# R-GCN edge gather and scatter: gather offsets read straight from the resident index table, and ring slots released by the scatter matmuls

A Trainium2 kernel in raw Bass, reviewed for correctness before it was run.

## The reference

~~~python
import numpy as np
import jax
import jax.numpy as jnp
def _softmax(x, axis=-1):
    return jax.nn.softmax(x, axis=axis)
def _gelu(x):
    return jax.nn.gelu(x, approximate=True)
def _silu(x):
    return jax.nn.silu(x)
def _sigmoid(x):
    return jax.nn.sigmoid(x)
def _layernorm(x, axis=-1, eps=1e-05):
    m = jnp.mean(x, axis=axis, keepdims=True)
    v = jnp.var(x, axis=axis, keepdims=True)
    return (x - m) / jnp.sqrt(v + eps)
def _scatter_add(tgt, idx, src, axis=0):
    return tgt.at[idx].add(src)
def _segment_sum(src, seg, n):
    return jax.ops.segment_sum(src, seg, n)
kernel_name = 'mk_gps_d1_gnn_r8_b07dec'
def setup_inputs(seed: int=0):
    np.random.seed(seed)
    _w = jnp.asarray
    def _rec_inputs():
        import jax
        import jax.numpy as jnp
        _gk = jax.random.key(seed)
        x = -0.0003713 + 1 * jax.random.normal(jax.random.fold_in(_gk, 1), (6250, 256), jnp.float32)
        _s = jax.random.randint(jax.random.fold_in(_gk, 2), (100000,), 0, 6250, jnp.int32)
        _d = jax.random.randint(jax.random.fold_in(_gk, 3), (100000,), 0, 6250, jnp.int32)
        _loop = jnp.arange(6250, dtype=jnp.int32)
        src = jnp.concatenate([_s, _d, _loop])
        dst = jnp.concatenate([_d, _s, _loop])
        _o = jnp.argsort(dst, stable=True)
        src = src[_o]
        dst = dst[_o]
        edge_type_8 = jax.random.randint(jax.random.fold_in(_gk, 12), (206250,), 0, 8, jnp.int32)
        return (x, src, dst, edge_type_8)
    x, src, dst, edge_type_8 = _rec_inputs()
    def _L0_gnn_setup():
        import jax, jax.numpy as jnp
        import numpy as np
        N_NODES = 6250
        N_EDGES = 37500
        N_REL = 8
        D = 256
        N_LAYERS = 3
        def _rgcn_layer(x, W, root, bias, src, dst, seg):
            agg = jax.ops.segment_sum(x[src], seg, num_segments=N_REL * N_NODES)
            agg = agg.reshape(N_REL, N_NODES, -1)
            return jnp.einsum('rnd,rde->ne', agg, W) + x @ root + bias
        key = jax.random.key(seed)
        k1, k2, k3, k4, k5 = jax.random.split(key, 5)
        x = jax.random.normal(k1, (N_NODES, D), dtype=jnp.float32)
        scale = 1.0 / np.sqrt(D)
        weights = jax.random.normal(k2, (N_LAYERS, N_REL, D, D), dtype=jnp.float32) * scale
        roots = jax.random.normal(k3, (N_LAYERS, D, D), dtype=jnp.float32) * scale
        biases = jnp.zeros((N_LAYERS, D), dtype=jnp.float32)
        edge_index = jax.random.randint(k4, (2, N_EDGES), 0, N_NODES, dtype=jnp.int64)
        edge_type = jax.random.randint(k5, (N_EDGES,), 0, N_REL, dtype=jnp.int64)
        return {'x': x, 'weights': weights, 'roots': roots, 'biases': biases, 'edge_index': edge_index, 'edge_type': edge_type}
    _L0_gnn_all = _L0_gnn_setup()
    _L0_gnn_in = {k: v for k, v in _L0_gnn_all.items() if k in ('weights', 'roots', 'biases')}
    del _L0_gnn_all
    def _L0_mix_setup():
        import jax, jax.numpy as jnp
        import numpy as np
        B, N, C = (8, 1024, 256)
        HEADS, DH, KR = (8, 32, 4)
        INNER = HEADS * DH
        FF = 4 * C
        EPS = 1e-05
        def layernorm(x, g, b):
            mu = jnp.mean(x, axis=-1, keepdims=True)
            var = jnp.mean((x - mu) ** 2, axis=-1, keepdims=True)
            return (x - mu) * jax.lax.rsqrt(var + EPS) * g + b
        key = jax.random.key(seed)
        ks = jax.random.split(key, 16)
        s = 0.02
        return {'x': jax.random.normal(ks[0], (B, N, C), jnp.float32), 'ln1_g': jnp.ones((C,), jnp.float32), 'ln1_b': jnp.zeros((C,), jnp.float32), 'Wx': jax.random.normal(ks[1], (C, INNER), jnp.float32) * s, 'bx': jnp.zeros((INNER,), jnp.float32), 'Wq': jax.random.normal(ks[2], (DH, KR), jnp.float32) * s, 'Wk': jax.random.normal(ks[3], (DH, KR), jnp.float32) * s, 'Wv': jax.random.normal(ks[4], (DH, DH), jnp.float32) * s, 'Wo': jax.random.normal(ks[5], (INNER, C), jnp.float32) * s, 'bo': jnp.zeros((C,), jnp.float32), 'ln2_g': jnp.ones((C,), jnp.float32), 'ln2_b': jnp.zeros((C,), jnp.float32), 'W1': jax.random.normal(ks[6], (C, FF), jnp.float32) * s, 'b1': jnp.zeros((FF,), jnp.float32), 'W2': jax.random.normal(ks[7], (FF, C), jnp.float32) * s, 'b2': jnp.zeros((C,), jnp.float32)}
    _L0_mix_all = _L0_mix_setup()
    _L0_mix_in = {k: v for k, v in _L0_mix_all.items() if k in ('ln1_g', 'ln1_b', 'Wx', 'bx', 'Wq', 'Wk', 'Wv', 'Wo', 'bo', 'ln2_g', 'ln2_b', 'W1', 'b1', 'W2', 'b2')}
    del _L0_mix_all
    def _L0_ffn_setup():
        import jax, jax.numpy as jnp
        import numpy as np
        NUM_EXPERTS = 8
        TOP_K = 2
        B, S, D = (8, 1024, 256)
        def _moe(tokens, router_w, w1, b1, w2, b2):
            N = tokens.shape[0]
            E = router_w.shape[0]
            logits = tokens.astype(jnp.float32) @ router_w.astype(jnp.float32).T
            probs = jax.nn.softmax(logits, axis=-1)
            rw, re = jax.lax.top_k(probs, TOP_K)
            if TOP_K > 1:
                rw = rw / jnp.maximum(rw.sum(-1, keepdims=True), 1e-12)
            rw = rw.astype(tokens.dtype)
            combine = jnp.zeros((N, E), tokens.dtype).at[jnp.arange(N)[:, None], re].set(rw)
            out = tokens
            for e in range(E):
                h = jax.nn.gelu(tokens @ w1[e] + b1[e], approximate=False)
                y = h @ w2[e] + b2[e]
                out = out + combine[:, e:e + 1] * y
            return out
        key = jax.random.key(seed)
        ks = jax.random.split(key, 4)
        scale = 1.0 / np.sqrt(D).astype(np.float32)
        return {'input_embeddings': jax.random.normal(ks[0], (B, S, D), jnp.float32), 'router_w': jax.random.normal(ks[1], (NUM_EXPERTS, D), jnp.float32) * scale, 'w1': jax.random.normal(ks[2], (NUM_EXPERTS, D, D), jnp.float32) * scale, 'b1': jnp.zeros((NUM_EXPERTS, D), jnp.float32), 'w2': jax.random.normal(ks[3], (NUM_EXPERTS, D, D), jnp.float32) * scale, 'b2': jnp.zeros((NUM_EXPERTS, D), jnp.float32)}
    _L0_ffn_all = _L0_ffn_setup()
    _L0_ffn_in = {k: v for k, v in _L0_ffn_all.items() if k in ('router_w', 'w1', 'b1', 'w2', 'b2')}
    del _L0_ffn_all
    return {'x': x, 'src': src, 'dst': dst, 'edge_type_8': edge_type_8, 'L0_gnn_weights': _L0_gnn_in['weights'], 'L0_gnn_roots': _L0_gnn_in['roots'], 'L0_gnn_biases': _L0_gnn_in['biases'], 'L0_mix_ln1_g': _L0_mix_in['ln1_g'], 'L0_mix_ln1_b': _L0_mix_in['ln1_b'], 'L0_mix_Wx': _L0_mix_in['Wx'], 'L0_mix_bx': _L0_mix_in['bx'], 'L0_mix_Wq': _L0_mix_in['Wq'], 'L0_mix_Wk': _L0_mix_in['Wk'], 'L0_mix_Wv': _L0_mix_in['Wv'], 'L0_mix_Wo': _L0_mix_in['Wo'], 'L0_mix_bo': _L0_mix_in['bo'], 'L0_mix_ln2_g': _L0_mix_in['ln2_g'], 'L0_mix_ln2_b': _L0_mix_in['ln2_b'], 'L0_mix_W1': _L0_mix_in['W1'], 'L0_mix_b1': _L0_mix_in['b1'], 'L0_mix_W2': _L0_mix_in['W2'], 'L0_mix_b2': _L0_mix_in['b2'], 'L0_ffn_router_w': _L0_ffn_in['router_w'], 'L0_ffn_w1': _L0_ffn_in['w1'], 'L0_ffn_b1': _L0_ffn_in['b1'], 'L0_ffn_w2': _L0_ffn_in['w2'], 'L0_ffn_b2': _L0_ffn_in['b2']}
def reference(x, src, dst, edge_type_8, L0_gnn_weights, L0_gnn_roots, L0_gnn_biases, L0_mix_ln1_g, L0_mix_ln1_b, L0_mix_Wx, L0_mix_bx, L0_mix_Wq, L0_mix_Wk, L0_mix_Wv, L0_mix_Wo, L0_mix_bo, L0_mix_ln2_g, L0_mix_ln2_b, L0_mix_W1, L0_mix_b1, L0_mix_W2, L0_mix_b2, L0_ffn_router_w, L0_ffn_w1, L0_ffn_b1, L0_ffn_w2, L0_ffn_b2):
    import jax
    import jax.numpy as jnp
    def _L0_gnn_ref(x, weights, roots, biases, edge_index, edge_type):
        import jax, jax.numpy as jnp
        import numpy as np
        N_NODES = 6250
        N_EDGES = 37500
        N_REL = 8
        D = 256
        N_LAYERS = 3
        def _rgcn_layer(x, W, root, bias, src, dst, seg):
            agg = jax.ops.segment_sum(x[src], seg, num_segments=N_REL * N_NODES)
            agg = agg.reshape(N_REL, N_NODES, -1)
            return jnp.einsum('rnd,rde->ne', agg, W) + x @ root + bias
        src, dst = (edge_index[0], edge_index[1])
        seg = edge_type * N_NODES + dst
        h = x
        for l in range(N_LAYERS - 1):
            h = jax.nn.relu(_rgcn_layer(h, weights[l], roots[l], biases[l], src, dst, seg))
        h = jax.nn.sigmoid(_rgcn_layer(h, weights[-1], roots[-1], biases[-1], src, dst, seg))
        return h
    def _L0_mix_ref(x, ln1_g, ln1_b, Wx, bx, Wq, Wk, Wv, Wo, bo, ln2_g, ln2_b, W1, b1, W2, b2):
        import jax, jax.numpy as jnp
        import numpy as np
        B, N, C = (8, 1024, 256)
        HEADS, DH, KR = (8, 32, 4)
        INNER = HEADS * DH
        FF = 4 * C
        EPS = 1e-05
        def layernorm(x, g, b):
            mu = jnp.mean(x, axis=-1, keepdims=True)
            var = jnp.mean((x - mu) ** 2, axis=-1, keepdims=True)
            return (x - mu) * jax.lax.rsqrt(var + EPS) * g + b
        b, n, c = x.shape
        h = layernorm(x, ln1_g, ln1_b)
        xm = h @ Wx + bx
        xm = xm.reshape(b, n, HEADS, DH).transpose(0, 2, 1, 3)
        q = jax.nn.softmax(xm @ Wq, axis=-1)
        k = jax.nn.softmax(xm @ Wk, axis=-2)
        v = xm @ Wv
        kv = jnp.einsum('bhnr,bhnd->bhrd', k, v)
        qkv = jnp.einsum('bhnr,bhrd->bhnd', q, kv)
        attn = qkv.transpose(0, 2, 1, 3).reshape(b, n, INNER) @ Wo + bo
        fx = attn + x
        h2 = layernorm(fx, ln2_g, ln2_b)
        m = jax.nn.gelu(h2 @ W1 + b1, approximate=False) @ W2 + b2
        return m + fx
    def _L0_ffn_ref(input_embeddings, router_w, w1, b1, w2, b2):
        import jax, jax.numpy as jnp
        import numpy as np
        NUM_EXPERTS = 8
        TOP_K = 2
        B, S, D = (8, 1024, 256)
        def _moe(tokens, router_w, w1, b1, w2, b2):
            N = tokens.shape[0]
            E = router_w.shape[0]
            logits = tokens.astype(jnp.float32) @ router_w.astype(jnp.float32).T
            probs = jax.nn.softmax(logits, axis=-1)
            rw, re = jax.lax.top_k(probs, TOP_K)
            if TOP_K > 1:
                rw = rw / jnp.maximum(rw.sum(-1, keepdims=True), 1e-12)
            rw = rw.astype(tokens.dtype)
            combine = jnp.zeros((N, E), tokens.dtype).at[jnp.arange(N)[:, None], re].set(rw)
            out = tokens
            for e in range(E):
                h = jax.nn.gelu(tokens @ w1[e] + b1[e], approximate=False)
                y = h @ w2[e] + b2[e]
                out = out + combine[:, e:e + 1] * y
            return out
        b, s, d = input_embeddings.shape
        tokens = input_embeddings.reshape(b * s, d)
        return _moe(tokens, router_w, w1, b1, w2, b2).reshape(b, s, d)
    edge_index = jnp.stack([src, dst])
    xn = _layernorm(x, axis=-1)
    x = x + _L0_gnn_ref(xn, L0_gnn_weights, L0_gnn_roots, L0_gnn_biases, edge_index, edge_type_8) + _L0_mix_ref(xn[None], L0_mix_ln1_g, L0_mix_ln1_b, L0_mix_Wx, L0_mix_bx, L0_mix_Wq, L0_mix_Wk, L0_mix_Wv, L0_mix_Wo, L0_mix_bo, L0_mix_ln2_g, L0_mix_ln2_b, L0_mix_W1, L0_mix_b1, L0_mix_W2, L0_mix_b2)[0]
    x = x + _L0_ffn_ref(_layernorm(x, axis=-1)[None], L0_ffn_router_w, L0_ffn_w1, L0_ffn_b1, L0_ffn_w2, L0_ffn_b2)[0]
    return x
_drawn_inputs = setup_inputs
def setup_inputs(seed=0):
    import zlib
    import numpy as np
    out = dict(_drawn_inputs(seed))
    spreads = {'L0_gnn_biases': (0.0, 0.763),
     'L0_mix_ln1_g': (1.0, 0.6),
     'L0_mix_ln1_b': (0.0, 0.8),
     'L0_mix_bx': (0.0, 0.8),
     'L0_mix_bo': (0.0, 0.567),
     'L0_mix_ln2_g': (1.0, 0.6),
     'L0_mix_ln2_b': (0.0, 2.0),
     'L0_mix_b1': (0.0, 1.262),
     'L0_mix_b2': (0.0, 0.527),
     'L0_ffn_b1': (0.0, 0.499),
     'L0_ffn_b2': (0.0, 0.335)}
    factors = {'L0_mix_Wx': 8.0, 'L0_mix_Wq': 8.0, 'L0_mix_Wk': 8.0, 'L0_mix_Wv': 8.0, 'L0_mix_Wo': 8.0}
    for name, (base, spread) in spreads.items():
        noise = np.random.default_rng([zlib.crc32(name.encode()), seed]).standard_normal(out[name].shape)
        drawn = base * np.exp(spread * noise) if base else spread * noise
        out[name] = jnp.asarray(drawn.astype(out[name].dtype))
    for name, factor in factors.items():
        out[name] = (out[name] * factor).astype(out[name].dtype)
    return out
~~~

## The kernel before

This version passed the check below.

Parts that the change does not touch are left out, as marked.

~~~python
import numpy as np
import concourse.bass as bass
from concourse import mybir
from concourse.alu_op_type import AluOpType as ALU
from contextlib import ExitStack
FP32 = mybir.dt.float32
I32 = mybir.dt.int32
U32 = mybir.dt.uint32
ACT = mybir.ActivationFunctionType
AX = mybir.AxisListType
EPS = 1e-5
WIN = 125
WIN_A = 112
TILE = 128
TILES = 2
RING = 13
UNIT = 2
GROUP_A = 7
def gps_program(nc, t):
    nodes, D = t["x"].shape
    edges = t["src"].shape[0]
    R = t["L0_gnn_weights"].shape[1]
    ROWS = R + 1
    K = D // 128
    NW = nodes // WIN
    assert nodes % WIN == 0 and NW % 2 == 0
    body_edges = TILE * TILES * RING
    BODIES = -(-edges // body_edges)
    CHUNKS = BODIES * RING
    while CHUNKS % UNIT:
        BODIES += 1
        CHUNKS += RING
    UNITS = CHUNKS // UNIT
    NT = CHUNKS * TILES
    TB = -(-NT // 128)
    full_tiles = edges // TILE
    rest = edges - full_tiles * TILE
    full_blocks = full_tiles // 128
    last_rows = full_tiles - full_blocks * 128
    H, DH = 8, 32
    KR = t["L0_mix_Wq"].shape[1]
    HK = H * KR
    FF = t["L0_mix_W1"].shape[1]
    FJ = FF // 128
    E = t["L0_ffn_w1"].shape[0]
    PADDED = 1 << 20
    QK = 4 * KR
    BDW = 2 * QK + 128
    table = [nc.dram_tensor(f"table{l}", [nodes * ROWS, D], FP32).ap() for l in range(3)]
    table_nodes = [a.rearrange("(n r) d -> n (r d)", r=ROWS) for a in table]
    xn_dram = nc.dram_tensor("xn_scratch", [nodes, D], FP32).ap()
    res_dram = nc.dram_tensor("res_scratch", [nodes, D], FP32).ap()
    tile_ends_dram = nc.dram_tensor("tile_ends", [2, TB * 128], FP32).ap()
    with ExitStack() as ctx:
        ctx.enter_context(nc.allow_non_contiguous_dma(reason="a few vectors go to a feature a partition"))
        def sb(name, shape, dt=FP32):
            return ctx.enter_context(nc.sbuf_tensor(name, shape, dt))
        def sem(name):
            return ctx.enter_context(nc.semaphore(name))
        ident = sb("ident", [128, 128])
        iota_win = sb("iota_win", [128, WIN])
        win_base = sb("win_base", [128, NW])
        neg_half = sb("neg_half", [WIN, 1])
        zero_col = sb("zero_col", [128, 1])
        act_warm = sb("act_warm", [128, 1])
        ones_row = sb("ones_row", [HK, WIN])
        head_mask = sb("head_mask", [HK, D])
        iota_e = sb("iota_e", [WIN, E])
        gather_idx = sb("gather_idx", [128, TB * 128], I32)
        targets = sb("targets", [128, TB * 128])
        idx_now = sb("idx_now", [128, RING * TILES], U32)
        ring = sb("ring", [128, RING * TILES * D])
        onehot = [sb(f"onehot{i}", [128, TILES, WIN]) for i in range(UNIT)]
        nodes_now = sb("nodes_now", [128, WIN])
        W = sb("W", [128, K, ROWS * D])
        bias_bc = sb("bias_bc", [WIN, 3, D])
        y_stage = [sb(f"y_stage{i}", [WIN, ROWS * D]) for i in range(2)]
        x_in = [sb(f"x_in{i}", [WIN, D]) for i in range(2)]
        xn_in = [sb(f"xn_in{i}", [WIN, D]) for i in range(2)]
        base_in = [sb(f"base_in{i}", [WIN, D]) for i in range(2)]
        hT = [sb(f"hT{i}", [128, K, WIN]) for i in range(2)]
        h_win = sb("h_win", [WIN, D])
        xhat = sb("xhat", [WIN, D])
        xhatT = sb("xhatT", [128, K, WIN])
        xmT = sb("xmT", [128, K, WIN])
        stats = sb("stats", [WIN, 6])
        mv = sb("mv", [WIN, 2])
        rstd = sb("rstd", [WIN, 1])
        ln1_scale = sb("ln1_scale", [WIN, NW])
        ln1_shift = sb("ln1_shift", [WIN, NW])
        Wx = sb("Wx", [128, K, D])
        Wo = sb("Wo", [128, K, D])
# ... lines 93 to 102 left out
        VW = D + 1
# ... lines 104 to 124 left out
        GB = FJ // K
# ... lines 126 to 128 left out
        top8 = sb("top8", [WIN, 8])
        top8_idx = sb("top8_idx", [WIN, 8], U32)
        top_idx = sb("top_idx", [WIN, 2])
        probs = sb("probs", [WIN, E])
# ... lines 133 to 136 left out
        NB_INTS = NW + 3
# ... lines 138 to 140 left out
        PREP = TB * 128
# ... lines 142 to 147 left out
        SP_ = max(n for n in range(1, 129) if edges % n == 0)
        ordC = edges // SP_
        assert 3 * ordC <= RING * TILES * D
        order_a = ring[:, 0:ordC].bitcast(I32)
        order_b = ring[:, ordC:2 * ordC].bitcast(I32)
# ... lines 153 to 157 left out
        assert 5 * PREP + 2 * NT + UNITS <= big_cols
        ends_row = sb("ends_row", [128, 2, TB])
        thresholds = sb("thresholds", [NW, 1])
        def ps(name, shape):
            return ctx.enter_context(nc.psum_tensor(name, shape, FP32))
# ... lines 163 to 174 left out
        prep_tr = sem("prep_tr")
        prep_ev = sem("prep_ev")
        ends_stored = sem("ends_stored")
        ends_loaded = sem("ends_loaded")
        bounds_tr = sem("bounds_tr")
        bounds_done = sem("bounds_done")
        W_loaded = sem("W_loaded")
        gnn_bias_loaded = sem("gnn_bias_loaded")
        mix_loaded = sem("mix_loaded")
        moe_loaded = sem("moe_loaded")
        x_loaded = [sem(f"x_loaded{i}") for i in range(2)]
        xn_loaded = [sem(f"xn_loaded{i}") for i in range(2)]
        base_loaded = [sem(f"base_loaded{i}") for i in range(2)]
        var_ready = sem("var_ready")
        rstd_ready = sem("rstd_ready")
        router_chain = sem("router_chain")
        b2_taken = sem("b2_taken")
        dve_chain = sem("dve_chain")
        xn_ready = sem("xn_ready")
        ln1_ready = sem("ln1_ready")
        xn_stored = [sem(f"xn_stored{i}") for i in range(2)]
        tr_done = sem("tr_done")
        hT_ready = sem("hT_ready")
        y_done = sem("y_done")
        y_evac_act = sem("y_evac_act")
        y_evac_dve = sem("y_evac_dve")
        table_stored = [sem(f"table_stored{i}") for i in range(2)]
        idx_loaded = [sem("idx_loaded_a"), sem("idx_loaded_b")]
        gathered = [sem(f"gathered{s}") for s in range(RING)]
        chunks_ready = sem("chunks_ready")
        slots_free = sem("slots_free")
        onehot_ready = sem("onehot_ready")
        nodes_set = sem("nodes_set")
        onehot_used = sem("onehot_used")
        out_done = sem("out_done")
        h_ready = sem("h_ready")
        xhat_ready = sem("xhat_ready")
        mixT_done = sem("mixT_done")
        xhatT_ready = sem("xhatT_ready")
        xm_done = sem("xm_done")
        xmT_ready = sem("xmT_ready")
        qkv_done = sem("qkv_done")
        qk_copied = sem("qk_copied")
        v_copied = sem("v_copied")
        mid_dve = sem("mid_dve")
        mid_ops = sem("mid_ops")
        mid_act = sem("mid_act")
        mid_pe = sem("mid_pe")
        q_ready = sem("q_ready")
# ... lines 224 to 252 left out
        EDGE_DMAS = (3 if full_blocks else 2) * 3 + 3
        N_MIX = 4 + 5 * K + FJ + 2 + 4 * 3 + 2 * E + 1
        def apart(eng):
            eng.sem_inc(waits_apart, 1)
        def stored_before(phase, turn):
            return turn * 32 + phase * 32 * (NW // 2)
        S_CHAIN, P2_CHAIN, P3_CHAIN, R_CHAIN = 4, 15, 13, 9
        block = ctx.enter_context(nc.Block())
        def read_int(eng, at, top):
            ap = bounds[0:1, bass.ds(at, 1)] if not isinstance(at, int) else bounds[0:1, at:at + 1]
            return eng.value_load(ap, min_val=0, max_val=top)
        LAST_TOP = (UNITS - 1) * NW
        def windows(eng, body, tail):
# ... lines 266 to 271 left out
        ORDER = (1, 0, 4, 2, 3)
        BANK = (0, 1, 2, 0, 1)
        @block.sync
        def _(sp):
            sp.wait_ge(prep_zeroed, 1)
            for name, dst in (("src", prep_i), ("edge_type_8", prep_t), ("dst", prep_d)):
                a = t[name]
                v = dst[:, 0:TB * 128].rearrange("p (b f) -> p b f", f=128)
                if full_blocks:
                    sp.dma_start(v[:, 0:full_blocks, :], a[0:full_blocks * 128 * TILE]
                                 .rearrange("(b p f) -> p b f", p=128, f=TILE)).then_inc(edges_loaded, 16)
                sp.dma_start(v[0:last_rows, full_blocks, :],
                             a[full_blocks * 128 * TILE:full_tiles * TILE]
                             .rearrange("(p f) -> p f", f=TILE)).then_inc(edges_loaded, 16)
                sp.dma_start(v[last_rows:last_rows + 1, full_blocks, 0:rest],
                             a[full_tiles * TILE:edges].rearrange("(p f) -> p f", p=1)).then_inc(edges_loaded, 16)
            a = t["dst"]
            sp.dma_start(order_a[0:SP_, :], a.rearrange("(p f) -> p f", p=SP_)).then_inc(edges_loaded, 16)
            sp.dma_start(order_b[0:SP_ - 1, :], a[1:1 + (SP_ - 1) * ordC]
                         .rearrange("(p f) -> p f", p=SP_ - 1)).then_inc(edges_loaded, 16)
            sp.dma_start(order_b[SP_ - 1:SP_, 0:ordC - 1], a[1 + (SP_ - 1) * ordC:edges]
                         .rearrange("(p f) -> p f", p=1)).then_inc(edges_loaded, 16)
            sp.wait_ge(ends_stored, 1)
            for i in range(2):
                sp.dma_start(tile_ends_dram[i, :].rearrange("(b p) -> p b", p=128),
                             ends_row[:, i, :]).then_inc(ends_stored, 16)
            sp.wait_ge(ends_stored, 1 + 32)
            sp.dma_start(ends_bc[:, :, :], tile_ends_dram[:, 0:NT].unsqueeze(0)
                         .broadcast_to([NW, 2, NT])).then_inc(ends_loaded, 16)
            sp.wait_ge(prep_ev, 2 * TB)
            groups = ((0, GROUP_A), (GROUP_A, RING))
            for g, (s0, s1) in enumerate(groups):
                sp.dma_start(idx_now[:, s0 * TILES:s1 * TILES],
                             gather_idx[:, s0 * TILES:s1 * TILES].bitcast(U32)).then_inc(idx_loaded[g], 16)
            sp.wait_ge(bounds_done, 1)
            passes = read_int(sp, NW, NW)
            turns = sp.snap(passes * (BODIES * 3))
            with sp.Fori(0, turns) as turn:
                nxt = sp.snap(((turn + 1) % BODIES) * (RING * TILES))
                for g, (s0, s1) in enumerate(groups):
                    for s in range(s0, s1):
                        sp.wait_ge(gathered[s], (turn + 1) * (16 * TILES))
                        sp.sem_inc(chunks_ready, 1)
                    sp.dma_start(idx_now[:, s0 * TILES:s1 * TILES],
                                 gather_idx[:, bass.ds(nxt + s0 * TILES, (s1 - s0) * TILES)]
                                 .bitcast(U32)).then_inc(idx_loaded[g], 16)
            sp.wait_ge(idx_loaded[0], turns * 16 + 16)
            sp.wait_ge(idx_loaded[1], turns * 16 + 16)
            apart(sp)
        @block.gpsimd
        def _(pool):
            lo = full_blocks * 128
            nc.gpsimd.memset(prep_i[:, lo:TB * 128], 0)
            nc.gpsimd.memset(prep_t[:, lo:TB * 128], 0)
            nc.gpsimd.memset(order_b[:, ordC - 1:ordC], PADDED)
            nc.gpsimd.memset(prep_d[:, lo:TB * 128], PADDED).then_inc(prep_zeroed, 1)
            nc.gpsimd.memset(ident[:], 1.0).then_inc(consts_made, 1)
            pool.wait_ge(consts_made, 1)
            nc.gpsimd.affine_select(out=ident[:], in_=ident[:], compare_op=ALU.is_equal, fill=0.0,
                                    base=0, pattern=[[-1, 128]], channel_multiplier=1).then_inc(consts_made, 1)
            nc.gpsimd.iota(iota_win[:, :], pattern=[[1, WIN]], base=0, channel_multiplier=0,
                           allow_small_or_imprecise_dtypes=True)
            nc.gpsimd.iota(win_base[:, :], pattern=[[WIN, NW]], base=0, channel_multiplier=0,
                           allow_small_or_imprecise_dtypes=True)
            nc.gpsimd.iota(iota_e[:, :], pattern=[[1, E]], base=0, channel_multiplier=0,
                           allow_small_or_imprecise_dtypes=True)
            nc.gpsimd.iota(thresholds[:, :], pattern=[[0, 1]], base=WIN, channel_multiplier=WIN,
                           allow_small_or_imprecise_dtypes=True)
            nc.gpsimd.memset(neg_half[:], -0.5)
            nc.gpsimd.memset(zero_col[:], 0.0)
            nc.gpsimd.memset(ones_row[:], 1.0)
            nc.gpsimd.memset(ones_col[:], 1.0)
            nc.gpsimd.memset(Wqkv[:], 0.0)
            nc.gpsimd.memset(head_mask[:], 1.0).then_inc(consts_made, 1)
            pool.wait_ge(consts_made, 3)
            mask = head_mask[:, :].rearrange("p (h d) -> p h d", h=H)
            nc.gpsimd.affine_select(out=mask, in_=mask, compare_op=ALU.is_ge, fill=0.0,
                                    base=0, pattern=[[-KR, H], [0, DH]], channel_multiplier=1).then_inc(consts_made, 1)
            pool.wait_ge(consts_made, 4)
            nc.gpsimd.affine_select(out=mask, in_=mask, compare_op=ALU.is_ge, fill=0.0,
                                    base=KR - 1, pattern=[[KR, H], [0, DH]], channel_multiplier=-1).then_inc(consts_made, 1)
            pool.wait_ge(consts_made, 5)
            with pool.Fori(0, 2 * NW) as i:
                pool.wait_ge(var_ready, i + 1)
                nc.gpsimd.tensor_tensor(rstd[:, :], mv[:, 1:2], neg_half[:, :], ALU.pow).then_inc(rstd_ready, 1)
            pool.wait_ge(bounds_done, 1)
            passes = read_int(pool, NW, NW)
            layer_turns = pool.snap(passes * BODIES)
            for l in range(3):
                for i in range(2):
                    pool.wait_ge(table_stored[i], 32 * (NW // 2) * (l + 1))
                with pool.Fori(0, layer_turns) as i:
                    turn = pool.snap(layer_turns * l + i)
                    for s in range(RING):
                        if s in (0, GROUP_A):
                            pool.wait_ge(idx_loaded[int(s == GROUP_A)], turn * 16 + 16)
                        pool.wait_ge(slots_free, turn * RING + (s + 1))
                        apart(pool)
                        for j in range(TILES):
                            c = s * TILES + j
                            nc.gpsimd.indirect_dma_start(
                                ring[:, c * D:(c + 1) * D], None, table[l],
                                bass.IndirectOffsetOnAxis(ap=idx_now[:, c:c + 1], axis=0)).then_inc(gathered[s], 16)
        @block.scalar
        def _(act):
            def evac_y(phase, win, blocks):
                w, parity, turn = win
                T = w + phase * NW
                if 0 in blocks and not (phase == 0 and isinstance(w, int) and w < 2):
                    act.wait_ge(table_stored[parity], stored_before(phase, turn))
                for b in blocks:
                    act.wait_ge(y_done, T * 5 + (ORDER.index(b) + 1))
                    nc.scalar.copy(y_stage[parity][:, b * 2 * D:(b + 1) * 2 * D],
                                   ps_y[BANK[b]][0:WIN, 0:2 * D]).then_inc(y_evac_act, 1)
            def store_y(phase, win):
                w, parity, _ = win
                T = w + phase * NW
                act.wait_ge(y_evac_act, T * 3 + 3)
                act.wait_ge(y_evac_dve, T * 2 + 2)
                for p0, p1 in ((0, WIN_A), (WIN_A, WIN)):
                    act.dma_start(table_nodes[phase][bass.ds(w * WIN + p0, p1 - p0), :],
                                  y_stage[parity][p0:p1, :]).then_inc(table_stored[parity], 16)
            def warm(function):
                nc.scalar.activation(act_warm[:, :], zero_col[:, :], function)
# ... lines 396 to 400 left out
            def rows(a, w):
                return a[bass.ds(w * WIN, WIN), :]
            def load_W(l):
                for k in range(K):
# ... lines 405 to 424 left out
            mix(W2[:, :, :], t["L0_mix_W2"].rearrange("(j p) e -> p j e", p=128))
            for i, name in enumerate(("ln1_g", "ln1_b", "bx", "ln2_g", "ln2_b")):
                for k in range(K):
                    mix(cols[:, i, k:k + 1], t["L0_mix_" + name][k * 128:(k + 1) * 128].unsqueeze(1))
# ... lines 429 to 441 left out
            def phase0(cur, prev):
                w, parity, turn = cur
                if prev and not (isinstance(w, int) and w == NW - 1):
                    act.wait_ge(xn_ready, w)
                    act.dma_start(x_in[1 - parity][:, :], rows(t["x"], w + 1)).then_inc(x_loaded[1 - parity], 16)
# ... lines 447 to 461 left out
            def base_rows(l, w):
                return table_nodes[l][bass.ds(w * WIN, WIN), R * D:ROWS * D]
            def load_base(l, w, parity):
                act.dma_start(base_in[parity][:, :], base_rows(l, w)).then_inc(base_loaded[parity], 16)
            def phase1(cur, prev):
                w, parity, turn = cur
                load_base(0, w, parity)
                if not (isinstance(w, int) and w == NW - 1):
                    if prev:
                        act.wait_ge(xhat_ready, w)
                    act.dma_start(xn_in[1 - parity][:, :], rows(xn_dram, w + 1)).then_inc(xn_loaded[1 - parity], 16)
                act.wait_ge(xn_loaded[parity], turn * 16 + 16)
                nc.scalar.activation(xhat[:, :], xn_in[parity][:, :], ACT.Identity,
                                     scale=ln1_scale[:, bass.ds(w, 1)],
                                     bias=ln1_shift[:, bass.ds(w, 1)]).then_inc(xhat_ready, 1)
                act.wait_ge(mixT_done, w + 1)
                for k in range(K):
# ... lines 479 to 488 left out
                act.wait_ge(qkv_done, w + 1)
                nc.scalar.copy(v_all[:, bass.ds(w, 1), 0:D].rearrange("p w (c d) -> p (w c) d", c=K),
                               ps_c[0:WIN, 0:K * BDW].rearrange("p (c d) -> p c d", c=K)[:, :, 2 * QK:BDW]
                               ).then_inc(v_copied, 1)
# ... lines 493 to 515 left out
            def copy_q(w):
                nc.scalar.copy(q_cur[:, :].rearrange("p (c j) -> p c j", c=K),
                               qk_all[:, bass.ds(w * K, K), 0:QK]).then_inc(q_ready, 1)
            copy_q(0)
            def phase2(cur, prev):
                w, parity, turn = cur
                warm(ACT.Gelu)
                load_base(1, w, parity)
# ... lines 524 to 605 left out
        def _(dve):
            def evac_y(phase, win):
                w, parity, turn = win
                T = w + phase * NW
                if not (phase == 0 and isinstance(w, int) and w < 2):
                    dve.wait_ge(table_stored[parity], stored_before(phase, turn))
                dve.wait_ge(y_done, T * 5 + 1)
                nc.vector.tensor_copy(y_stage[parity][:, 2 * D:4 * D], ps_y[1][0:WIN, 0:2 * D]).then_inc(y_evac_dve, 1)
# ... lines 614 to 637 left out
            nc.vector.tensor_reduce(ends_row[:, 0, :], d3, axis=AX.X, op=ALU.min)
            nc.vector.tensor_reduce(ends_row[:, 1, :], d3, axis=AX.X, op=ALU.max).then_inc(ends_stored, 1)
            once(nc.vector.memset(order_cnt[:], 0.0))
            once(nc.vector.tensor_tensor(order_c[0:SP_, :], order_a[0:SP_, :], order_b[0:SP_, :], ALU.is_gt))
            once(nc.vector.tensor_reduce(order_cnt[0:SP_, :], order_c[0:SP_, :], axis=AX.X, op=ALU.add))
            for i in range(2 * TB):
                b = i // 2
                dve.wait_ge(prep_tr, i + 1)
                dst = (gather_idx, targets)[i % 2]
                nc.vector.tensor_copy(dst[:, b * 128:(b + 1) * 128], ps_y[i % 2][:, 0:128]).then_inc(prep_ev, 1)
            dve.wait_ge(ends_loaded, 16)
            firsts = ends_bc[:, 0, :].rearrange("p (c j) -> p c j", j=TILES * UNIT)[:, :, 0]
# ... lines 650 to 669 left out
            def phase0(cur, prev):
                w, parity, turn = cur
                done = w * S_CHAIN
                chain = Chain(dve_chain, dve)
                dve.wait_ge(x_loaded[parity], turn * 16 + 16)
                if not (isinstance(w, int) and w < 2):
                    dve.wait_ge(xn_stored[parity], turn * 16)
                chain(nc.vector.bn_stats(stats[:, :], x_in[parity][:, :]), done)
                apart(dve)
# ... lines 679 to 695 left out
            windows(dve, phase0, lambda win: evac_y(0, win))
            def onehot_unit(l, w, pos):
                n = dve.snap(((steps * l if l else 0) + pos + w) * UNIT)
                col = dve.snap((pos % UNITS) * (TILES * UNIT))
                for u in range(UNIT):
                    dve.wait_ge(onehot_used, n + (u + 1))
                    nc.vector.tensor_tensor(
                        onehot[u][:, :, :],
                        targets[:, bass.ds(col + u * TILES, TILES)].unsqueeze(2).broadcast_to([128, TILES, WIN]),
                        nodes_now[:, :].unsqueeze(1).broadcast_to([128, TILES, WIN]),
                        ALU.is_equal).then_inc(onehot_ready, 1)
            def first_onehots(l, w, first):
                if l or not (isinstance(w, int) and w == 0):
                    dve.wait_ge(onehot_ready, dve.snap(((steps * l if l else 0) + first + w) * UNIT))
                    apart(dve)
                nc.vector.tensor_scalar(nodes_now[:, :], iota_win[:, :], win_base[:, bass.ds(w, 1)], None,
# ... lines 712 to 715 left out
            steps = dve.snap(read_int(dve, NW - 1, LAST_TOP) + NW)
            def phase_windows(l, before, body, tail):
                first = dve.alloc_register(f"first_dve{l}")
                last = dve.alloc_register(f"last_dve{l}")
# ... lines 720 to 756 left out
            nc.vector.tensor_reduce(kmax_part[:, :].rearrange("p (c j) -> p c j", c=K), k_by_col,
                                    axis=AX.X, op=ALU.max).then_inc(mid_ops, 1)
            dve.wait_ge(mid_pe, 1)
            once(nc.vector.tensor_reduce(kmax[:, :], ps_a[0:HK, 0:WIN], axis=AX.X, op=ALU.max))
# ... lines 761 to 782 left out
            def phase2(cur, prev):
                w, parity, turn = cur
                done = w * P2_CHAIN + NW * S_CHAIN
                chain = Chain(dve_chain, dve)
                dve.wait_ge(xn_loaded[parity], turn * 16 + (16 + 16 * (NW // 2)))
                dve.wait_ge(x_loaded[parity], turn * 16 + (16 + 16 * (NW // 2)))
                chain(nc.vector.tensor_tensor(fx[:, :], xn_in[parity][:, :], mix_bc[:, 0, :], ALU.add), done)
                dve.wait_ge(attn_done, w + 1)
# ... lines 791 to 804 left out
            def residual(win):
                w, parity, _ = win
                if not (isinstance(w, int) and w == 0):
                    dve.wait_ge(res_stored, w * 16)
                dve.wait_ge(ffo_done, w + 1)
# ... lines 810 to 814 left out
            def layer_out(cur):
                w, parity, turn = cur
                done = w * P3_CHAIN + NW * (S_CHAIN + P2_CHAIN)
                chain = Chain(dve_chain, dve)
                dve.wait_ge(tanh_ready, w + 1)
                dve.wait_ge(xn_loaded[parity], turn * 16 + (16 + 2 * 16 * (NW // 2)))
                chain(nc.vector.scalar_tensor_tensor(out=fx[:, :], in0=h_win[:, :], scalar=0.5,
                                                     in1=xn_in[parity][:, :], op0=ALU.mult, op1=ALU.add), done)
                chain(nc.vector.bn_stats(stats[:, :], fx[:, :]), done)
                apart(dve)
                chain(nc.vector.bn_aggr(mv[:, :], stats[:, :]), done)
                rsqrt(chain, done, mv[:, 1:2])
                nc.vector.tensor_scalar(xhat[:, :], fx[:, :], mv[:, 0:1], newton[:, 2:3],
                                        ALU.subtract, ALU.mult).then_inc(t_ready, 1)
                dve.wait_ge(t_ready, w + 1)
                if not (isinstance(w, int) and w < 2):
                    dve.wait_ge(out_stored[parity], turn * 16)
                chain(nc.vector.tensor_tensor(acc[parity][:, :], fx[:, :], xhat[:, :], ALU.add), done)
                return chain.n
            def router(win, meanwhile=None):
                w = win[0]
                chain = Chain(router_chain, dve)
                done = w * R_CHAIN
                dve.wait_ge(logits_done, w + 1)
                nc.vector.tensor_reduce(small[:, 0:1], ps_a[0:WIN, 0:E], axis=AX.X, op=ALU.max,
                                        negate=True).then_inc(lmax_ready, 1)
                if meanwhile:
                    meanwhile()
                dve.wait_ge(rexp_ready, w + 1)
                chain(nc.vector.reciprocal(small[:, 4:5], small[:, 1:2]), done)
                chain(nc.vector.tensor_scalar(probs[:, :], probs[:, :], small[:, 4:5], None, ALU.mult), done)
                apart(dve)
                chain(nc.vector.max(out=top8[:, :], in_=probs[:, :]), done)
                apart(dve)
                chain(nc.vector.max_index(out=top8_idx[:, :], in_max=top8[:, :], in_values=probs[:, :]), done)
                chain(nc.vector.tensor_copy(top_idx[:, :], top8_idx[:, 0:2]), done)
# ... lines 851 to 860 left out
            def take(win, experts):
                w, parity, turn = win
                for e in experts:
                    if e % 2 == 0:
# ... lines 865 to 894 left out
        def _(pe):
            pe.sem_inc(slots_free, RING)
            pe.sem_inc(onehot_used, UNIT)
            pe.wait_ge(consts_made, 5)
            pe.wait_ge(prep_ready, 1)
            for i in range(2 * TB):
                b = i // 2
                if i >= 2:
                    pe.wait_ge(prep_ev, i - 1)
                src = (prep_f, prep_df)[i % 2]
                nc.tensor.transpose(ps_y[i % 2][:, 0:128], src[:, b * 128:(b + 1) * 128], ident[:, :]).then_inc(prep_tr, 1)
            pe.wait_ge(prep_chain, 5)
            nc.tensor.matmul(ps_a[0:1, 0:NW], bounds_f[:, 0:1], ident[0:NW, 0:NW], start=True, stop=True)
            nc.tensor.matmul(ps_a[0:1, NW:NW + 1], order_cnt[:, 0:1], ones_col[:, :], start=True, stop=True).then_inc(bounds_tr, 1)
            def transform(phase, win, src):
                T = win[0] + phase * NW
                if not (isinstance(T, int) and T == 0):
                    pe.wait_ge(hT_ready, T)
                for k in range(K):
# ... lines 914 to 916 left out
            def products(phase, win, blocks=ORDER):
                w, parity, _ = win
                T = w + phase * NW
                first = isinstance(T, int) and T == 0
                pe.wait_ge(hT_ready, T + 1)
                for b in blocks:
                    if b == 0 and not first:
                        pe.wait_ge(y_evac_act, T * 3)
                    if b == 3:
                        pe.wait_ge(y_evac_act, T * 3 + 1)
                    if b == 1 and not first:
                        pe.wait_ge(y_evac_dve, T * 2)
                    if b == 4:
# ... lines 930 to 933 left out
                                                W[:, k, b * 2 * D:b * 2 * D + n], start=(k == 0), stop=(k == K - 1))
                    last.then_inc(y_done, 1)
            pe.wait_ge(W_loaded, 16 * (K + 1))
            pe.wait_ge(prep_ev, 2 * TB)
            def phase0(cur, prev):
                w, parity, _ = cur
                pe.wait_ge(xn_ready, w + 1)
                transform(0, cur, xn_in[parity])
                if prev:
                    products(0, prev)
            windows(pe, phase0, lambda win: products(0, win))
            steps = pe.snap(read_int(pe, NW - 1, LAST_TOP) + NW)
            layer_positions = pe.snap(read_int(pe, NW, NW) * CHUNKS)
            extra = pe.snap(read_int(pe, NW + 1, NW))
            def scatter(l, cur, first, last):
                w, parity, turn = cur
                free = {0: (h_ready, 0), 1: (h_ready, NW), 2: (tanh_ready, 0)}[l]
                if not (isinstance(w, int) and w == 0):
                    pe.wait_ge(free[0], w + free[1])
                elif l:
                    pe.wait_ge(h_ready, l * NW)
                def unit(pos, start):
                    n = pe.snap(((steps * l if l else 0) + pos + w) * UNIT)
                    for u in range(UNIT):
                        ch = pos * UNIT + u
                        pe.wait_ge(chunks_ready, ch + (layer_positions * l + 1) if l else ch + 1)
                        slot = pe.snap((ch % RING) * (TILES * D))
                        pe.wait_ge(onehot_ready, n + (u + 1))
                        for j in range(TILES):
                            mm = nc.tensor.matmul(ps_out[0:WIN, 0:D], onehot[u][:, j, :],
                                                  ring[:, bass.ds(slot + j * D, D)],
                                                  start=(start and u == 0 and j == 0), stop=False)
                        mm.then_inc(onehot_used, 1)
                    return n
                unit(first, True)
                with pe.If(last > first):
                    with pe.Fori(first + 1, last + 1) as pos:
                        n = unit(pos, False)
                        pe.wait_ge(onehot_used, n + UNIT)
                        pe.sem_inc(slots_free, UNIT)
                pe.wait_ge(base_loaded[parity], turn * 16 + (16 + l * 16 * (NW // 2)))
                nc.tensor.matmul(ps_out[0:WIN, 0:D], ident[0:WIN, 0:WIN], base_in[parity][:, :],
                                 start=False, stop=True).then_inc(out_done, 1)
            def phase_windows(l, before, body, tail):
                first = pe.alloc_register(f"first_pe{l}")
                pe.reg_mov(first, 0)
                def whole(cur, prev):
                    before(cur, prev)
                    last = read_int(pe, cur[0], LAST_TOP)
                    scatter(l, cur, pe.snap(first, min_val=0, max_val=LAST_TOP), last)
                    pe.reg_mov(first, last)
                    body(cur, prev)
                windows(pe, whole, tail)
                pe.wait_ge(onehot_used, steps * ((l + 1) * UNIT) + UNIT)
                apart(pe)
                with pe.Fori(0, extra) as _:
                    pe.sem_inc(slots_free, UNIT)
            pe.wait_ge(mix_loaded, 16 * N_MIX)
            pe.wait_ge(W_loaded, 16 * (K + 1) * 2)
            def phase1(cur, prev):
                w = cur[0]
# ... lines 995 to 1012 left out
                for c in range(K):
                    last = nc.tensor.matmul(ps_c[0:WIN, c * BDW:(c + 1) * BDW], xmT[:, c, :], Wqkv[:, :],
                                            start=True, stop=True)
                last.then_inc(qkv_done, 1)
                if prev:
                    products(1, prev, (2, 3))
            def output_transposed(phase):
                def body(cur, prev):
                    pe.wait_ge(h_ready, cur[0] + ((phase - 1) * NW + 1))
                    transform(phase, cur, h_win)
                return body
            phase_windows(0, phase1, output_transposed(1), lambda win: products(1, win))
            pe.wait_ge(mid_ops, 1)
            nc.tensor.transpose(ps_a[0:HK, 0:WIN], kmax_part[:, :], ident[0:WIN, 0:WIN]).then_inc(mid_pe, 1)
            pe.wait_ge(mid_ops, 2)
            nc.tensor.matmul(ps_b[0:WIN, 0:HK], ones_row[:, :], kdiag[:, :], start=True, stop=True).then_inc(mid_pe, 1)
            pe.wait_ge(mid_act, 2)
            for w in range(NW):
# ... lines 1031 to 1061 left out
            def phase2(cur, prev):
# ... lines 1063 to 1067 left out
                pe.wait_ge(qT_ready, w + 1)
                nc.tensor.matmul(ps_a[0:WIN, 0:D], qT[:, :], kvWo[:, :], start=True, stop=True).then_inc(attn_done, 1)
                if prev:
                    down_projection(prev)
# ... lines 1072 to 1093 left out
            def experts(win):
# ... lines 1095 to 1109 left out
                def down(e):
                    pe.wait_ge(act_done, w * E + (e + 1))
                    if e >= 4 and e % 2 == 0:
                        pe.wait_ge(acc_done, w * E + (e - 2))
                    for f in range(K):
# ... lines 1115 to 1121 left out
                for e in range(3, E + 3):
# ... lines 1123 to 1129 left out
                    if e == 6:
                        pe.wait_ge(combT_ready, w + 1)
                        nc.tensor.matmul(ps_a[0:WIN, 0:D], combT[:, :], b2e[:, :], start=True,
                                         stop=True).then_inc(b2_done, 1)
            def phase3_before(cur, prev):
                if prev:
# ... lines 1136 to 1140 left out
_OUT = "out_0_dram"
def kernel(**inputs):
# ... lines 1143 to 1146 left out
    for name, value in inputs.items():
        a = np.ascontiguousarray(value)
        arrays[f"in_{name}_dram"] = a
        t[name] = nc.dram_tensor(f"in_{name}_dram", a.shape, mybir.dt.from_np(a.dtype), kind="ExternalInput").ap()
    t["out"] = nc.dram_tensor(_OUT, arrays["in_x_dram"].shape, FP32, kind="ExternalOutput").ap()
# ... lines 1152 to 1155 left out
~~~

## The change

The gathers of source rows took their offsets from `idx_now`, a small buffer that the sync engine refilled by DMA on every turn of the ring. The change unrolls all the chunks of a pass on GpSimd, so each gather names its column of `gather_idx` statically and the refill with its two semaphores goes away. On TensorE, the wait for the previous unit and the separate `sem_inc` are replaced by an increment on the first matmul of the next unit. Ring slots are then handed back without stalling the PE sequencer.

~~~diff
--- before.py
+++ after.py
@@ -14,9 +14,8 @@
 TILE = 128
 TILES = 2
 RING = 13
 UNIT = 2
-GROUP_A = 7
 def gps_program(nc, t):
     nodes, D = t["x"].shape
     edges = t["src"].shape[0]
     R = t["L0_gnn_weights"].shape[1]
@@ -67,9 +66,8 @@
         head_mask = sb("head_mask", [HK, D])
         iota_e = sb("iota_e", [WIN, E])
         gather_idx = sb("gather_idx", [128, TB * 128], I32)
         targets = sb("targets", [128, TB * 128])
-        idx_now = sb("idx_now", [128, RING * TILES], U32)
         ring = sb("ring", [128, RING * TILES * D])
         onehot = [sb(f"onehot{i}", [128, TILES, WIN]) for i in range(UNIT)]
         nodes_now = sb("nodes_now", [128, WIN])
         W = sb("W", [128, K, ROWS * D])
@@ -198,9 +196,8 @@
         y_done = sem("y_done")
         y_evac_act = sem("y_evac_act")
         y_evac_dve = sem("y_evac_dve")
         table_stored = [sem(f"table_stored{i}") for i in range(2)]
-        idx_loaded = [sem("idx_loaded_a"), sem("idx_loaded_b")]
         gathered = [sem(f"gathered{s}") for s in range(RING)]
         chunks_ready = sem("chunks_ready")
         slots_free = sem("slots_free")
         onehot_ready = sem("onehot_ready")
@@ -297,28 +294,15 @@
                              ends_row[:, i, :]).then_inc(ends_stored, 16)
             sp.wait_ge(ends_stored, 1 + 32)
             sp.dma_start(ends_bc[:, :, :], tile_ends_dram[:, 0:NT].unsqueeze(0)
                          .broadcast_to([NW, 2, NT])).then_inc(ends_loaded, 16)
-            sp.wait_ge(prep_ev, 2 * TB)
-            groups = ((0, GROUP_A), (GROUP_A, RING))
-            for g, (s0, s1) in enumerate(groups):
-                sp.dma_start(idx_now[:, s0 * TILES:s1 * TILES],
-                             gather_idx[:, s0 * TILES:s1 * TILES].bitcast(U32)).then_inc(idx_loaded[g], 16)
             sp.wait_ge(bounds_done, 1)
             passes = read_int(sp, NW, NW)
             turns = sp.snap(passes * (BODIES * 3))
             with sp.Fori(0, turns) as turn:
-                nxt = sp.snap(((turn + 1) % BODIES) * (RING * TILES))
-                for g, (s0, s1) in enumerate(groups):
-                    for s in range(s0, s1):
-                        sp.wait_ge(gathered[s], (turn + 1) * (16 * TILES))
-                        sp.sem_inc(chunks_ready, 1)
-                    sp.dma_start(idx_now[:, s0 * TILES:s1 * TILES],
-                                 gather_idx[:, bass.ds(nxt + s0 * TILES, (s1 - s0) * TILES)]
-                                 .bitcast(U32)).then_inc(idx_loaded[g], 16)
-            sp.wait_ge(idx_loaded[0], turns * 16 + 16)
-            sp.wait_ge(idx_loaded[1], turns * 16 + 16)
-            apart(sp)
+                for s in range(RING):
+                    sp.wait_ge(gathered[s], (turn + 1) * (16 * TILES))
+                    sp.sem_inc(chunks_ready, 1)
         @block.gpsimd
         def _(pool):
             lo = full_blocks * 128
             nc.gpsimd.memset(prep_i[:, lo:TB * 128], 0)
@@ -355,24 +339,25 @@
                 pool.wait_ge(var_ready, i + 1)
                 nc.gpsimd.tensor_tensor(rstd[:, :], mv[:, 1:2], neg_half[:, :], ALU.pow).then_inc(rstd_ready, 1)
             pool.wait_ge(bounds_done, 1)
             passes = read_int(pool, NW, NW)
-            layer_turns = pool.snap(passes * BODIES)
+            pool.wait_ge(prep_ev, 2 * TB)
             for l in range(3):
                 for i in range(2):
                     pool.wait_ge(table_stored[i], 32 * (NW // 2) * (l + 1))
-                with pool.Fori(0, layer_turns) as i:
-                    turn = pool.snap(layer_turns * l + i)
-                    for s in range(RING):
-                        if s in (0, GROUP_A):
-                            pool.wait_ge(idx_loaded[int(s == GROUP_A)], turn * 16 + 16)
-                        pool.wait_ge(slots_free, turn * RING + (s + 1))
+                with pool.Fori(0, passes) as p:
+                    before = pool.snap((passes * l + p) * CHUNKS)
+                    for chunk in range(CHUNKS):
+                        s = chunk % RING
+                        pool.wait_ge(slots_free, before + (chunk + 1))
                         apart(pool)
                         for j in range(TILES):
                             c = s * TILES + j
+                            tile = chunk * TILES + j
                             nc.gpsimd.indirect_dma_start(
                                 ring[:, c * D:(c + 1) * D], None, table[l],
-                                bass.IndirectOffsetOnAxis(ap=idx_now[:, c:c + 1], axis=0)).then_inc(gathered[s], 16)
+                                bass.IndirectOffsetOnAxis(ap=gather_idx[:, tile:tile + 1].bitcast(U32), axis=0)
+                                ).then_inc(gathered[s], 16)
         @block.scalar
         def _(act):
             def evac_y(phase, win, blocks):
                 w, parity, turn = win
@@ -951,9 +936,9 @@
                 if not (isinstance(w, int) and w == 0):
                     pe.wait_ge(free[0], w + free[1])
                 elif l:
                     pe.wait_ge(h_ready, l * NW)
-                def unit(pos, start):
+                def unit(pos, start, frees):
                     n = pe.snap(((steps * l if l else 0) + pos + w) * UNIT)
                     for u in range(UNIT):
                         ch = pos * UNIT + u
                         pe.wait_ge(chunks_ready, ch + (layer_positions * l + 1) if l else ch + 1)
@@ -962,16 +947,15 @@
                         for j in range(TILES):
                             mm = nc.tensor.matmul(ps_out[0:WIN, 0:D], onehot[u][:, j, :],
                                                   ring[:, bass.ds(slot + j * D, D)],
                                                   start=(start and u == 0 and j == 0), stop=False)
+                            if frees and u == 0 and j == 0:
+                                mm.then_inc(slots_free, UNIT)
                         mm.then_inc(onehot_used, 1)
-                    return n
-                unit(first, True)
+                unit(first, True, False)
                 with pe.If(last > first):
                     with pe.Fori(first + 1, last + 1) as pos:
-                        n = unit(pos, False)
-                        pe.wait_ge(onehot_used, n + UNIT)
-                        pe.sem_inc(slots_free, UNIT)
+                        unit(pos, False, True)
                 pe.wait_ge(base_loaded[parity], turn * 16 + (16 + l * 16 * (NW // 2)))
                 nc.tensor.matmul(ps_out[0:WIN, 0:D], ident[0:WIN, 0:WIN], base_in[parity][:, :],
                                  start=False, stop=True).then_inc(out_done, 1)
             def phase_windows(l, before, body, tail):
~~~

## The check

The check is the build for the chip, then a run in the instruction-level simulator with its race detector on. The run must end, and the outputs must be finite and agree with the reference within bounds. The ways it can end:

A. it passes
B. a data race: two accesses to the same memory (SBUF, PSUM or DRAM) that nothing orders, a PSUM bank conflict among them
C. a semaphore race: a wait that different increments can meet, or an increment or clear that is not ordered with a wait and can change what the wait sees
D. deadlock or hang: instructions wait on each other for ever, whether the build finds the cycle, the simulator stops, or the run times out
E. NaN or inf turns up in an output or on the way
F. wrong values: finite, but they differ from the reference by more than the check allows
G. a read of memory that was never written or still holds another tile's data, or an access out of bounds
H. the build refuses the kernel: no space, an operand or instruction that the hardware rules do not allow, or a check of the builder such as low-precision accumulation
I. the chip stops the program with an error

## The review, before the run

**Counts.** There are 206250 edges and 3328 edges a body, so BODIES = 62, CHUNKS = 806, UNITS = 403, NT = 1612 and TB = 13.

**Gather indices.** The old column was `nxt + s*TILES + j`, with `nxt` = body·26. The new one is `chunk*TILES + j`, with chunk = body·13 + s, so the two are equal. The largest column is 1611 of 1664. CHUNKS is a multiple of RING, so `chunk % RING` agrees with the PE's `ch % RING` in every layer.

**Writer and readers of `gather_idx`.** DVE writes it once, each copy incrementing `prep_ev`. Pool now has `pool.wait_ge(prep_ev, 2 * TB)` before its first gather. The old refill read the table through all three layers, so it stays intact. The dtype remains U32 through `bitcast`.

**The ring's earlier use.** `order_a` and `order_b` are views of `ring`. Pool still waits for `bounds_done` before any gather. Losing `idx_loaded` removes no ordering needed there.

**Slot release, the place deserving the least trust.**
- Pool waits for `before + (chunk + 1)` on `slots_free`. After 13 initial credits, chunk c needs c − 12 further credits, which means chunk c − 13 must be consumed.
- The first matmul of unit pos raises the total to 13 + 2·pos, which permits overwriting chunks below 2·pos, exactly units 0 to pos − 1.
- The old wait `n + UNIT` on `onehot_used` also meant only that the previous unit was finished, so the condition is unchanged.
- It now rests on matmuls completing in order, as the Trainium skill's TensorE page states. The passing version already relied on this: only the j = 1 matmul increments `onehot_used`, yet that covers the j = 0 reads of `onehot[u]` and `ring`.
- A unit shared by two windows is kept: `unit(first, True, False)` frees nothing, and the next position frees it once.

**Layer totals.** The input is sorted, so passes = 1. Advancing to position 402 frees 804 slots, and the unchanged `extra` loop supplies the last two. That loop follows `pe.wait_ge(onehot_used, steps * ((l + 1) * UNIT) + UNIT)`. The last onehot increment comes from a later matmul than the last `slots_free` increment, so the sequencer increments remain ordered after the matmul ones. Mixing an initial `sem_inc` with matmul increments has a precedent in `onehot_used`.

**Deadlock.** Unit pos needs chunks through 2·pos + 1. Credits issued by pos − 1 allow chunks through 2·pos + 10. Pool, sync and PE therefore keep moving.

**Gather semaphore.** Each slot gets two DMAs of 16 per turn, and sync waits for `(turn + 1) * 32`. The next gather into that slot follows sync's wait through `chunks_ready`, the matmul, `slots_free` and Pool. No later completion can satisfy the earlier wait. At most 26 gathers are outstanding, as before.

**Build.**
- The program grows from 78 to 4836 gather instructions, and one loop body holds 806 register-valued waits. `before` is one live value; the temporaries must be recycled. Pool makes no later `read_int`, so holding `passes` looks safe.
- `mm.then_inc(slots_free, UNIT)` adds 2 on a compute instruction, where visible compute instructions add 1. The skill's overview gives 1 for compute semaphores, so a refusal is conceivable. However, `sem_inc(slots_free, UNIT)` and `sem_inc(slots_free, RING)` already used larger values, including directly after a register-valued wait.
- Removing `idx_now` only frees space.

**Numerics and initialisation.** The matmul order, start flags and PSUM groups do not change. Padding indices remain the same zeros, so no new unwritten read appears.

Chances: A 76, B 4, C 4, D 3, E 0.5, F 1, G 1, H 10, I 0.5.

Forecast: A

## The result

The version passed the check. It also gave the right result on a Trainium2 chip.

## Which parts matter

Each of these was run through the same check:

- the change without its part at lines 955 to 973 (from `def unit(pos, start):`) of the kernel before: passed the check

## Why

Every release and every gather column keeps its old meaning, and both forms of the slot release passed the check.

**Gather columns.** The refill put column body·26 + s·2 + j of `gather_idx` into `idx_now`. The new line `tile = chunk * TILES + j`, with chunk = body·13 + s, names the same column. The last is 805·2 + 1 = 1611, inside 13·128 = 1664. The slot is `s = chunk % RING`, and 806 = 62·13, so the slots start at 0 in every pass, as the PE's `ch % RING` expects. Had CHUNKS not been a multiple of RING, a second pass within a layer would have read other slots than Pool filled.

**Writer and reader of the table.** DVE makes 26 copies, 13 into `gather_idx` and 13 into `targets`, each adding one to `prep_ev`. The dropped sync wait moved to Pool: `pool.wait_ge(prep_ev, 2 * TB)`. Without it a longer path would still give the order: PE waits for the same count before the products whose results reach the table stores that Pool waits for through `table_stored`. Nothing shown rewrites the table later, so the two refill semaphores had nothing left to guard.

**Slot release.** Pool gathers chunk c only when `slots_free` reaches `before + (chunk + 1)`.
- In layer 0, the release on the first matmul of unit p lifts the count to 13 + 2p.
- The newest chunk then allowed is 12 + 2p. It overwrites chunk 2p − 1, the last of unit p − 1.
- The increment fires when that matmul completes. The Trainium skill's TensorE page says matmuls complete in program order, so every read of unit p − 1 is over.

The old `pe.wait_ge(onehot_used, n + UNIT)` stated the same condition from the sequencer.

**Units shared by two windows.** `unit(first, True, False)` frees nothing. Had it freed, the first matmul of unit 0 would give 15 credits. Pool could then overwrite slots 0 and 1 while unit 0's later matmuls still read them, and each window would add two surplus credits.

**One semaphore, two kinds of increment.** Start-up and layer end use `sem_inc`; the units use matmul increments. At layer end, `pe.wait_ge(onehot_used, steps * ((l + 1) * UNIT) + UNIT)` waits for a matmul issued after the last releasing one, so the later `sem_inc` cannot overtake it.

**Sync's count.** Each slot receives two DMAs of 16 a turn, and sync waits for `(turn + 1) * (16 * TILES)`. The next gather into a slot needs the credit that follows `chunks_ready`, so it cannot meet the earlier wait.

**The runs.** The version with the old release and the new gathers passed, and so did the full change. The new gathers therefore do not depend on the new release. The new release over the old `idx_now` refill was not run.

**Not settled.** That `passes` is 1 and that `extra` supplies the last two credits rests partly on lines left out. Unsorted destinations were not run, nor, if `passes` is 1, was more than one pass. The slips above are arguments from the code and were not run either.

## On a chip

The simulator pass leaves open whether real matmul completion and indirect-DMA timing keep the order that the slot release relies on; the version also gave the right result on a Trainium2 chip, so for these inputs no break of that order showed in the result. What stays open is other inputs, such as several passes, and any change in speed; this rests on the code and the stated results, since no timing is shown.

## The review in hindsight

The forecast was right. The deciding step was the credit count: "The first matmul of unit pos raises the total to 13 + 2·pos, which permits overwriting chunks below 2·pos, exactly units 0 to pos − 1." Together with the comparison to the old `n + UNIT` wait, it shows that the release moved from the sequencer to the engine without changing what it promises.

The largest remaining doubt, 10 for a build refusal, went to the unrolled Pool body and to the increment of 2 on a matmul. The build accepted both.

One flaw is real but small. "The input is sorted, so passes = 1" and the statement that the `extra` loop supplies the last two credits are given as settled, yet the lines that compute both values are partly left out. They should have been marked as inferred. The gather argument does not need them, because `before` scales with `passes`; the layer-end total does.

## What to carry to other kernels

When a buffer's release moves from a sequencer increment to an engine instruction, write down the count after each release and the newest write it permits, then check that every read of the overwritten bytes belongs to an instruction completing no later than the releasing one. Units read by two loop trips need their release counted once. When a staging copy is removed, carry over the wait that stood before it to the engine that now reads the source, and check that the source is not rewritten while it is read.
